# A change to a kernel

A Trainium2 kernel in raw Bass. Each change is traced through the code before it is run; then its result is given, and at the end why.

## The inputs

From the reference program:

~~~python
kernel_name = 'mk_gps_d2_gnn_r32_60f088'
~~~

The reference program's inputs, by name, type and shape:

~~~text
x: float32 [3125, 256]
src: int32 [50000]
dst: int32 [50000]
edge_type_6: int32 [50000]
edge_weight: float32 [50000]
L0_gnn_W: float32 [4, 256, 64]
L0_gnn_bias: float32 [4, 64]
L0_gnn_ln1_g: float32 [4, 64]
L0_gnn_ln1_b: float32 [4, 64]
L0_gnn_ln2_g: float32 [256]
L0_gnn_ln2_b: float32 [256]
L0_mix_Wqkv: float32 [256, 768]
L0_mix_Wout: float32 [256, 256]
L0_mix_gamma: float32 [256]
L0_ffn_Wr: float32 [256, 8]
L0_ffn_br: float32 [8]
L0_ffn_W1: float32 [8, 256, 256]
L0_ffn_b1: float32 [8, 256]
L0_ffn_g1: float32 [8, 256]
L0_ffn_be1: float32 [8, 256]
L0_ffn_m1: float32 [8, 256]
L0_ffn_v1: float32 [8, 256]
L0_ffn_W2: float32 [8, 256, 256]
L0_ffn_b2: float32 [8, 256]
L0_ffn_g2: float32 [8, 256]
L0_ffn_be2: float32 [8, 256]
L0_ffn_m2: float32 [8, 256]
L0_ffn_v2: float32 [8, 256]
L0_ffn_Wo: float32 [8, 256, 256]
L0_ffn_bo: float32 [8, 256]
L1_gnn_W: float32 [6, 256, 256]
L1_gnn_b: float32 [6, 256]
L1_gnn_in_proj_w: float32 [768, 256]
L1_gnn_in_proj_b: float32 [768]
L1_gnn_attn_out_w: float32 [256, 256]
L1_gnn_attn_out_b: float32 [256]
L1_gnn_proj_w: float32 [256, 256]
L1_gnn_proj_b: float32 [256]
L1_mix_ln1_w: float32 [256]
L1_mix_ln1_b: float32 [256]
L1_mix_Wx: float32 [256, 256]
L1_mix_bx: float32 [256]
L1_mix_Wq: float32 [32, 32]
L1_mix_Wk: float32 [32, 32]
L1_mix_Wv: float32 [32, 32]
L1_mix_Wo: float32 [256, 256]
L1_mix_bo: float32 [256]
L1_mix_ln2_w: float32 [256]
L1_mix_ln2_b: float32 [256]
L1_mix_W1: float32 [1024, 256]
L1_mix_b1: float32 [1024]
L1_mix_W2: float32 [256, 1024]
L1_mix_b2: float32 [256]
L1_ffn_router_w: float32 [32, 256]
L1_ffn_router_b: float32 [32]
L1_ffn_W1: float32 [32, 256, 64]
L1_ffn_b1: float32 [32, 64]
L1_ffn_W2: float32 [32, 64, 256]
L1_ffn_b2: float32 [32, 256]
~~~

## The kernel

This version passes the check below. Parts that the changes do not touch are left out, as marked.

~~~python
from contextlib import ExitStack
import numpy as np
import concourse.bass as bass
from concourse import mybir
F32 = mybir.dt.float32
I32 = mybir.dt.int32
U32 = mybir.dt.uint32
ALU = mybir.AluOpType
ACT = mybir.ActivationFunctionType
AX = mybir.AxisListType
NODES = 3125
D = 256
P = 125
TILES = NODES // P
# ... lines 15 to 18 left out
EDGES = 50000
ETILES = EDGES // P
EB = 8
EROWS = 100
EBLK = ETILES // EROWS
REL = 6
# ... lines 25 to 29 left out
EXP = 32
EH = 64
# ... lines 32 to 38 stand in the diff
LOOK = 4
TURNS = ETILES // EB
def gps_two_layers(nc, A, out):
    ctx = ExitStack()
    with ctx:
        def sb(name, shape, dt=F32):
            return ctx.enter_context(nc.sbuf_tensor(name, shape, dt))
        def sem(name):
            return ctx.enter_context(nc.semaphore(name))
        def dram(name, shape, dt=F32):
            return nc.dram_tensor(name, shape, dt, kind="Internal").ap()
        ps = [ctx.enter_context(nc.psum_tensor(f"bank{i}", [128, 512], F32)) for i in range(8)]
# ... lines 51 to 54 left out
        rows = sb("rows", [P, TILES * D])
        ident = sb("ident", [128, 128])
# ... lines 57 to 63 left out
        gather_col = (src0.bitcast(I32), src1.bitcast(I32))
        zeros = sb("zeros", [128, D + 1])
# ... lines 66 to 72 stand in the diff
        class Counted:
            def __init__(self, handle, base):
                self.sem, self.base = handle, base
        counts = {}
        def counted(name, total):
            if name not in counts:
                counts[name] = [sem(name), 0]
            handle, base = counts[name]
            counts[name][1] += total
            return Counted(handle, base)
        class Carver:
            def __init__(self):
                self.at = 0
# ... lines 86 to 92 left out
        def phase_end(e, n):
            e.drain().then_inc(phase_done, 1)
            e.wait_ge(phase_done, engines * n)
        job_done = sem("job_done")
        def job_end(e, n):
            e.drain().then_inc(job_done, 1)
            e.wait_ge(job_done, 3 * n)
        def weave(e, step, first, turns, pieces):
            with e.Fori(0, turns) as k:
                for u in range(EB):
                    step(e, first + k, u)
                    for piece in pieces.get(u, ()):
                        piece(k)
        paces = {n: sem(f"pace_{n}") for n in ("act", "pool", "dve", "pe")}
        def own(e, name):
            e.sem_inc(paces[name], 1)
        def tiles(e, body, n=2):
            turns = TILES // n
            with e.Fori(0, turns) as k:
                for u in range(n):
                    body(n * k + u, u, k)
            for u in range(TILES % n):
                body(n * turns + u, u, turns)
        def tiles_lagged(e, ahead, behind):
            ahead(0, 0, 0)
            with e.Fori(0, TILES // 2) as k:
                ahead(2 * k + 1, 1, k)
                behind(2 * k, 0, k)
                ahead(2 * k + 2, 0, k + 1)
                behind(2 * k + 1, 1, k)
            behind(TILES - 1, 0, TILES // 2)
        def col(ap, i, n=1):
            return ap[:, bass.ds(i, n)]
        def cm(v):
            return v.rearrange("(c p) n -> p c n", p=128)
        def as3(ap, b):
            return ap.rearrange("p (a b) -> p a b", b=b)
        def over(ap, n):
            return ap.unsqueeze(2).broadcast_to([ap.shape[0], ap.shape[1], n])
        def row_of(v, n, parts=128):
            return v.rearrange("(a n) -> a n", a=1).broadcast_to([parts, n])
# ... lines 134 to 144 left out
        class Norm:
            def __init__(s, src, dst, affine, nb=5, turned=True):
                s.src, s.dst, s.affine, s.nb, s.make_turned = src, dst, affine, nb, turned
                s.stats_ready = counted("ln_stats_ready", 1)
                s.rstd_ready = counted("ln_rstd_ready", 1)
                if turned:
                    s.stage_ready = counted("ln_stage_ready", TILES)
                    s.turned = counted("ln_turned", TILES + nb)
                    s.turned_out = counted("ln_turned_out", TILES + nb)
                c = Carver()
                c.at = NORM_AT
                s.st = c(P, TILES * 6)
                s.a, s.b, s.q, s.mean, s.var, s.rstd = [c(P, TILES) for _ in range(6)]
                s.stage = as3(c(P, nb * D), D)
                c.at += 4 * max(0, affine - 1)
                s.gcol, s.bcol = c(128, 2), c(128, 2)
# ... lines 161 to 174 left out
            def turn(s, e, t, u):
                e.wait_ge(s.stage_ready.sem, s.stage_ready.base + t + 1)
                e.wait_ge(s.turned_out.sem, s.turned_out.base + t + 1)
                e.transpose(ps[u][:, 0:P], s.stage[:, u, 0:128], ident[0:P, 0:P])
                e.transpose(ps[u][:, P:2 * P], s.stage[:, u, 128:256], ident[0:P, 0:P]).then_inc(s.turned.sem, 1)
# ... lines 180 to 203 left out
            def tensor(s, e):
                e.sem_inc(s.turned.sem, s.nb)
                tiles(e, lambda t, u, k: s.turn(e, t, u), s.nb)
# ... lines 207 to 213 left out
            def woven_tensor(s, e, step, first):
                e.sem_inc(s.turned.sem, s.nb)
                weave(e, step, first, TILES // s.nb, {2 * b + 1: [lambda k, b=b: s.turn(e, s.nb * k + b, b)] for b in range(s.nb)})
                s.turn(e, TILES - 1, 0)
            def woven_scalar(s, e, step, first):
                e.sem_inc(s.turned_out.sem, s.nb)
                weave(e, step, first, TILES // s.nb, {2 * b + 1: [lambda k, b=b: s.move(e, s.nb * k + b, b)] for b in range(s.nb)})
# ... lines 221 to 234 stand in the diff
                s.pick = as3(c(P, EB * P), P)
                s.sums = as3(c(P, EB * (D + 1)), D + 1)
                s.same = c(P, P)
                s.junk = c(P, P)
                s.count = c(P, 1)
                s.move = c(P, 1)
                s.gather_index = c(P, EB, I32)
                s.scatter_index = c(P, EB, I32)
                assert c.at <= JOBS_AT
# ... lines 244 to 248 left out
            def sync_turns(s, e, first, last):
                with e.Fori(first, last) as i:
                    for h in range(2):
                        e.wait_ge(s.picked.sem, s.picked.base + (i - 1) * EB + (h + 1) * (EB // 2))
                        s.sync_load(e, i, h)
            def pick_tile(s, e, i, u):
                n = i * EB + u
                if u % (EB // 2) == 0:
                    half = s.keys_loaded[u // (EB // 2)]
                    e.wait_ge(half.sem, half.base + 16 * (i + 1))
# ... lines 259 to 261 left out
                if s.la == 0:
                    e.tensor_scalar(s.pick[:, u, :], keys, col(key_col[0], n), col(weight_col, n),
                                    ALU.is_equal, ALU.mult)
# ... lines 265 to 271 stand in the diff
                e.drain()
                e.tensor_scalar(s.move, s.count, 1.0, col(spare_gap[s.la], n), ALU.min, ALU.mult)
                e.drain()
# ... lines 275 to 281 stand in the diff
                s.pick_tile(e, i + (u + LOOK) // EB, (u + LOOK) % EB)
            def vector_end(s, e):
# ... lines 284 to 295 stand in the diff
                e.indirect_dma_start(out=s.got[:, u, 0:D], out_offset=None, in_=s.table[:, :],
# ... lines 297 to 312 stand in the diff
            def gpsimd_step(s, e, i, u):
                s.scatter(e, i, u)
                s.gather(e, i + (u + LOOK) // EB, (u + LOOK) % EB)
            def gpsimd_end(s, e):
                for u in range(EB):
# ... lines 318 to 325 stand in the diff
                n = i * EB + u
                e.wait_ge(s.picked.sem, s.picked.base + n + 1)
                e.wait_ge(s.gathered[u].sem, s.gathered[u].base + 16 * (i + 1))
                e.wait_ge(s.sums_out.sem, s.sums_out.base + n + 1)
# ... lines 330 to 344 stand in the diff
                s.used = counted("prj_used", TILES + 2)
                s.w = weights
                c = Carver()
                c.at = at
                s.stage = as3(c(P, 2 * D), D)
                s.lt = c(128, 2 * 2 * P).rearrange("p (u c n) -> p u c n", u=2, c=2)
                s.end = c.at
# ... lines 352 to 361 left out
            def turn(s, e, t, u):
                e.wait_ge(s.staged.sem, s.staged.base + t + 1)
                e.wait_ge(s.moved.sem, s.moved.base + t + 1)
                e.transpose(ps[u][:, 0:P], s.stage[:, u, 0:128], ident[0:P, 0:P])
                e.transpose(ps[u][:, P:2 * P], s.stage[:, u, 128:256], ident[0:P, 0:P]).then_inc(s.turned.sem, 1)
            def multiply(s, e, t, u):
                e.wait_ge(s.moved.sem, s.moved.base + t + 3)
                e.wait_ge(s.used.sem, s.used.base + t + 1)
                for c in range(2):
                    mm = e.matmul(ps[2 + u][0:P, 0:D], s.lt[:, u, c, :], s.w[:, c, :],
                                  start=(c == 0), stop=(c == 1))
                mm.then_inc(s.product.sem, 1)
            def move(s, e, t, u):
# ... lines 375 to 384 stand in the diff
            def out(s, u):
                return ps[2 + u][0:P, 0:D]
            def woven_tensor(s, e, step, first):
                e.sem_inc(s.turned.sem, 2)
# ... lines 389 to 405 left out
        class Attend:
            def __init__(s, at, scale, wqkv, bias, w_out):
# ... lines 408 to 522 left out
            def woven_vector(s, e, step, first, maxed):
# ... lines 524 to 552 left out
                def spread(t, u, k):
# ... lines 554 to 605 left out
        c.at = JOBS_AT
# ... lines 607 to 613 left out
        prj0 = Project(att0.m, att0.end)
        c.at = prj0.end
# ... lines 616 to 638 stand in the diff
            y = rows[:, lo * D:hi * D]
            mean, rs = (over(z[:, lo * heads:hi * heads], w) for z in (g_mean, g_rs))
# ... lines 641 to 664 left out
        gsem = {x: sem(f"gate_{x}") for x in ("lt_ready", "logits", "shifted", "exp")}
# ... lines 666 to 670 left out
        RW = REL * (D + 1)
# ... lines 672 to 681 stand in the diff
        c.at = at
# ... lines 683 to 691 left out
        scores = c(P, REL * REL * HEADS)
# ... lines 693 to 701 stand in the diff
        w_qkv1 = as3(c(128, 2 * 768), 768)
# ... lines 703 to 708 left out
        c.at = prj3.end
# ... lines 710 to 713 left out
        mlp_hidden_at = c.at
# ... lines 715 to 721 stand in the diff
        w_ao = as3(c(128, 2 * D), D)
        w_pr = as3(c(128, 2 * D), D)
        prj1.w, prj2.w = w_ao, w_pr
# ... lines 725 to 729 left out
        c.at = mlp_weights_at
# ... lines 731 to 734 left out
        assert c.at <= att1.m_at
        c.at = mlp_hidden_at
# ... lines 737 to 743 stand in the diff
        b_1 = c(128, 16)
# ... lines 745 to 763 stand in the diff
        ohT = rows[0:EXP, 0:NODES]
# ... lines 765 to 768 left out
        PRJ3_AT = ATT1_AT + TILES // 2
        LN4_AT = PRJ3_AT + TILES // 4
# ... lines 771 to 777 stand in the diff
        @block.sync
        def _(sp):
            sp.dma_start(as3(x_cur[:, :], D), A["x"].rearrange("(t p) d -> p t d", p=P)).then_inc(x_loaded, 16)
            for r, n in enumerate(("src", "dst", "edge_type_6")):
                sp.dma_start(as3(raw_i[r], P), A[n].rearrange("(a q j) -> q a j", q=EROWS, j=P)).then_inc(edge_loaded, 16)
            sp.dma_start(as3(raw_w, P), A["edge_weight"].rearrange("(a q j) -> q a j", q=EROWS, j=P)).then_inc(edge_loaded, 16)
            sp.wait_ge(edge_ready, 1)
            for la, k in enumerate((src_f, key1_f)):
                sp.dma_start(key_row[la].rearrange("(a q j) -> q a j", q=EROWS, j=P), as3(k, P)).then_inc(rows_written, 16)
            sp.wait_ge(rows_written, 32)
            phase_end(sp, 1)
# ... lines 789 to 795 stand in the diff
                msg[0].sync_load(sp, 0, h)
# ... lines 797 to 813 stand in the diff
            sp.dma_start(w_r[:, :, :], cm(A["L0_ffn_Wr"])).then_inc(ffn0_loaded, 16)
# ... lines 815 to 820 stand in the diff
                    sp.wait_ge(we_used, 2 * k + u + 1)
# ... lines 822 to 825 left out
            sp.dma_start(ln[3].gcol, A["mix1_ln1_w"]).then_inc(mix1_loaded, 16)
            sp.dma_start(ln[3].bcol, A["mix1_ln1_b"]).then_inc(mix1_loaded, 16)
            sp.dma_start(ln[4].gcol, A["mix1_ln2_w"]).then_inc(mix1_loaded, 16)
# ... lines 829 to 847 left out
            sp.dma_start(w_m1[:, :, :], cm(A["mix1_W1_T"])).then_inc(mlp_loaded, 16)
# ... lines 849 to 865 stand in the diff
            tiles(sp, load_rel)
            phase_end(sp, 12)
            sp.dma_start(w_ao[:, :, :], cm(A["gnn1_ao_T"])).then_inc(prj_loaded, 16)
            sp.dma_start(w_pr[:, :, :], cm(A["gnn1_pr_T"])).then_inc(prj_loaded, 16)
# ... lines 870 to 883 stand in the diff
            sp.dma_start(out.rearrange("(t p) d -> p t d", p=P), as3(x_cur[:, :], D)).then_inc(out_written, 16)
            sp.wait_ge(out_written, 16)
        @block.gpsimd
        def _(pool):
# ... lines 888 to 907 left out
            weave(pool, msg[0].gpsimd_step, NORM0_AT, TURNS - 1 - NORM0_AT, {})
# ... lines 909 to 922 stand in the diff
            pool.drain().then_inc(gparts, 1)
# ... lines 924 to 952 left out
            pool.sem_inc(asem["agg_free"], 1)
            def rel_sum(t, u, k):
                pool.wait_ge(rel_agg_loaded, 32 * (t + 1))
                pool.wait_ge(asem["turned"], t + 1)
                pool.tensor_tensor(agsum[:, :, :], ag1[:, 0, :, 0:D], ag1[:, 1, :, 0:D], ALU.add)
                pool.tensor_tensor(counts7[:, 0:REL].unsqueeze(2), ag1[:, 0, :, D:D + 1], ag1[:, 1, :, D:D + 1], ALU.add)
                pool.drain().then_inc(asem["summed"], 1)
                pool.sem_inc(asem["agg_free"], 1)
            def rel_prod(t, u, k):
                pool.wait_ge(asem["qkv_out"], REL * (t + 3))
                for i, r in enumerate(POOL_RELS):
                    pool.wait_ge(asem["pool_prod_used"], len(POOL_RELS) * t + i + 1)
                    pool.tensor_tensor(as3(pprod[:, i % 2, :], D), QK[:, u, r:r + 1, 0:D].broadcast_to([P, REL, D]),
                                       QK[:, u, :, D:2 * D], ALU.mult).then_inc(asem["pool_prod"], 1)
# ... lines 967 to 972 left out
            ln[5].gpsimd(pool)
# ... lines 974 to 979 stand in the diff
        @block.scalar
        def _(act):
# ... lines 982 to 996 left out
                act.wait_ge(gsem["logits"], t + 1)
                own(act, "act")
                act.activation(ltg[:, u, :, :], xnT[:, :, bass.ds(t * P, P)], ACT.Copy).then_inc(gsem["lt_ready"], 1)
# ... lines 1000 to 1004 left out
            with act.Fori(0, MOE // 2) as k:
                for u in range(2):
                    with act.Fori(0, CHUNKS) as c_:
                        ex = 2 * k + u
                        g = ex * CHUNKS + c_
                        for layer in range(2):
                            dst = (h1, h2)[layer]
                            for j in range(4):
                                h, oc = j // 2, j % 2
# ... lines 1014 to 1035 left out
            def gelu(c_, j):
                h, oc = j // 8, j % 8
                off, n = HALVES[h]
                act.wait_ge(m1_mm, c_ * 16 + j + 1)
                act.activation(m_h[:, oc, off:off + n], ps[j % 4][:, 0:n], ACT.Gelu,
                               bias=b_m1[:, oc:oc + 1]).then_inc(m1_out, 1)
            with act.Fori(0, CHUNKS) as c_:
                for at, units, _ in MLP_PLAN:
# ... lines 1044 to 1059 stand in the diff
            phase_end(act, 11)
            act.sem_inc(asem["qkv_out"], 2 * REL)
            def rel_move(t, u, k):
                act.wait_ge(asem["turned"], t + 2)
                for b in range(3):
                    act.activation(aT[:, 4 * b:4 * b + 4, :], as3(ps[b][:, 0:4 * P], P), ACT.Copy).then_inc(asem["moved"], 1)
# ... lines 1066 to 1068 left out
                act.drain().then_inc(asem["moved"], 1)
# ... lines 1070 to 1097 left out
            def ro_fill(t, u, k):
# ... lines 1099 to 1111 stand in the diff
                for j in range(32):
# ... lines 1113 to 1119 left out
        def _(pe):
# ... lines 1121 to 1131 left out
            job_end(pe, 1)
# ... lines 1133 to 1139 stand in the diff
            pe.wait_ge(bn_ready, 1)
            pe.sem_inc(gsem["logits"], 2)
            def logits(t, u, k):
                pe.wait_ge(gsem["lt_ready"], t + 1)
# ... lines 1144 to 1146 left out
                mm.then_inc(gsem["logits"], 1)
# ... lines 1148 to 1150 left out
            with pe.Fori(0, MOE // 2) as k:
                for u in range(2):
                    pe.wait_ge(we_loaded[u], 48 * (k + 1))
                    own(pe, "pe")
                    with pe.Fori(0, CHUNKS) as c_:
                        g = (2 * k + u) * CHUNKS + c_
                        for layer in range(2):
                            for j in range(4):
                                h, oc = j // 2, j % 2
# ... lines 1160 to 1200 left out
            def hidden(c_, j):
                h, oc = j // 8, j % 8
# ... lines 1203 to 1208 left out
            def output(c_, i):
# ... lines 1210 to 1214 left out
                mm.then_inc(m2_mm, 1)
            with pe.Fori(0, CHUNKS) as c_:
                for at, units, y in MLP_PLAN:
                    step(pe, MLP_AT + MLP_TURNS * c_ + at // EB, at % EB)
                    for j in units:
# ... lines 1220 to 1237 stand in the diff
                                   start=(oc == 0), stop=(oc == 1))
            mm.then_inc(asem["fold"], 1)
            phase_end(pe, 11)
            pe.sem_inc(asem["turned"], 1)
            def rel_turn(t, u, k):
                pe.wait_ge(asem["summed"], t + 1)
# ... lines 1244 to 1248 left out
                pe.transpose(ps[7][0:REL + 1, 0:P], counts7, ident[0:P, 0:P]).then_inc(asem["turned"], 1)
            def rel_qkv(t, u, k):
                for r in range(REL):
                    pe.wait_ge(asem["moved"], 4 * t + 4)
# ... lines 1253 to 1268 left out
            ln[5].tensor(pe)
# ... lines 1270 to 1288 stand in the diff
                    h, pc = j // 16, j % 16
# ... lines 1290 to 1305 left out
        def _(v):
# ... lines 1307 to 1349 left out
            add_mix0(TILES - 1)
# ... lines 1351 to 1357 stand in the diff
                v.tensor_tensor(col(rows, t * D, D), prjg.out(u), gnn_rows[:, 0, :], ALU.add)
                v.drain().then_inc(prjg.used.sem, 1)
# ... lines 1360 to 1384 left out
            for i in (0, 1):
                b_, g_, be_, m_, _ = (bnp[:, 5 * i + q, :] for q in range(5))
# ... lines 1387 to 1393 left out
            v.wait_ge(gsem["logits"], TILES + 2)
# ... lines 1395 to 1461 left out
            def add_mlp(c_, i):
# ... lines 1463 to 1465 left out
                v.drain().then_inc(m2_out, 1)
# ... lines 1467 to 1470 left out
            with v.Fori(0, CHUNKS) as c_:
                for n, (at, _, _) in enumerate(MLP_PLAN):
# ... lines 1473 to 1478 stand in the diff
            v.tensor_copy(row_mask, ident[0:REL + 1, 0:REL])
# ... lines 1480 to 1543 left out
            v.wait_ge(ffn1_loaded, 96)
# ... lines 1545 to 1567 stand in the diff
                v.drain()
# ... lines 1569 to 1584 left out
def kernel(**inputs):
# ... lines 1586 to 1590 left out
    def cols(v):
# ... lines 1592 to 1627 left out
~~~

## The check

Each version is built for the chip and then run in the instruction-level simulator with its race detector on. The run must end, and the outputs must be finite and agree with the reference within bounds. A version can fail by a data race, a semaphore race, a deadlock, NaN or inf, wrong values, a read of memory that it has not written, or a refusal by the build. The simulator fills memory that was never written with NaN and refuses most reads of bytes that still belong to an earlier tile.

## Change 1, to the kernel above

~~~diff
--- before.py
+++ after.py
@@ -32,7 +32,7 @@
 HID = 1024
 EPS = 1e-5
 BN_EPS = 1e-3
-TABLES = 2
+TABLES = (4, 2)
 AGG_ROWS = (3328, 18944)
 WIDTH = (D, D + 1)
 SEGS = (NODES, REL * NODES)
@@ -66,7 +66,7 @@
         ARENA = 24300
         arena = sb("arena", [128, ARENA])
         xn_table = dram("xn_table", [NODES, D])
-        agg = [[dram(f"agg{la}_{k}", [AGG_ROWS[la], WIDTH[la]]) for k in range(TABLES)] for la in range(2)]
+        agg = [[dram(f"agg{la}_{k}", [AGG_ROWS[la], WIDTH[la]]) for k in range(TABLES[la])] for la in range(2)]
         key_row = [dram(f"key_row{la}", [EDGES]) for la in range(2)]
         JOBS_AT = 6400
         NORM_AT = ARENA - 1600
@@ -221,14 +221,14 @@
                 s.move(e, TILES - 1, 0)
         class Messages:
             def __init__(s, la, table):
-                s.la, s.table, s.width = la, table, WIDTH[la]
+                s.la, s.table, s.width, s.tables = la, table, WIDTH[la], TABLES[la]
                 s.keys_loaded = [counted(f"msg_keys_loaded{h}", 16 * TURNS) for h in range(2)]
                 s.picked = counted("msg_picked", ETILES)
                 s.merged = counted("msg_merged", ETILES + EB)
                 s.sums_out = counted("msg_sums_out", ETILES + 2)
-                s.retired = counted("msg_retired", ETILES + 6)
                 s.gathered = [counted(f"msg_gathered{u}", 16 * TURNS) for u in range(EB)]
-                s.scattered = [counted(f"msg_scattered{k}", 32 + 16 * (ETILES // TABLES)) for k in range(TABLES)]
+                s.lag = EB // s.tables
+                s.scattered = [counted(f"msg_scattered{k}", 16 * (s.lag + ETILES // s.tables)) for k in range(s.tables)]
                 c = Carver()
                 s.keys = c(128, EB * P)
                 s.got = as3(c(P, EB * (D + 1)), D + 1)
@@ -265,7 +265,7 @@
                 else:
                     e.tensor_scalar(s.pick[:, u, :], keys, col(key_col[1], n), None, ALU.is_equal)
                 e.drain()
-                e.wait_ge(s.retired.sem, s.retired.base + n + 1)
+                s.buffer_landed(e, i, u)
                 e.tensor_tensor_reduce(out=s.junk, in0=s.same, in1=earlier[:, :], scale=1.0, scalar=0.0,
                                        op0=ALU.mult, op1=ALU.add, accum_out=s.count)
                 e.tensor_copy(s.gather_index[:, u:u + 1], col(gather_col[s.la], n))
@@ -275,7 +275,7 @@
                 e.tensor_tensor(s.scatter_index[:, u:u + 1], s.move, col(key_col[s.la], n), ALU.add)
                 e.drain().then_inc(s.picked.sem, 1)
             def vector_start(s, e):
-                e.sem_inc(s.retired.sem, 6)
+                s.cleared(e)
                 for u in range(LOOK):
                     s.pick_tile(e, 0, u)
             def vector_step(s, e, i, u):
@@ -284,12 +284,18 @@
                 for u in range(EB - LOOK):
                     s.vector_step(e, TURNS - 1, u)
             def clear(s, e):
-                for k in range(TABLES):
-                    half = AGG_ROWS[s.la] // 2
-                    for h in range(2):
-                        e.dma_start(agg[s.la][k][h * half:(h + 1) * half, :].rearrange("(p a) d -> p a d", p=128),
-                                    zeros[:, 0:s.width].unsqueeze(1).broadcast_to([128, half // 128, s.width])
+                part = AGG_ROWS[s.la] // s.lag
+                for k in range(s.tables):
+                    for h in range(s.lag):
+                        e.dma_start(agg[s.la][k][h * part:(h + 1) * part, :].rearrange("(p a) d -> p a d", p=128),
+                                    zeros[:, 0:s.width].unsqueeze(1).broadcast_to([128, part // 128, s.width])
                                     ).then_inc(s.scattered[k].sem, 16)
+            def cleared(s, e):
+                for k in range(s.tables):
+                    e.wait_ge(s.scattered[k].sem, s.scattered[k].base + 16 * s.lag)
+            def buffer_landed(s, e, i, u):
+                table = s.scattered[u % s.tables]
+                e.wait_ge(table.sem, table.base + 16 * (i * s.lag + u // s.tables + 1))
             def gather(s, e, i, u):
                 e.wait_ge(s.picked.sem, s.picked.base + i * EB + u + 1)
                 own(e, "pool")
@@ -297,16 +303,17 @@
                                      in_offset=bass.IndirectOffsetOnAxis(ap=s.gather_index[:, u:u + 1], axis=0)
                                      ).then_inc(s.gathered[u].sem, 16)
             def scatter(s, e, i, u):
-                table = s.scattered[u % TABLES]
+                table = s.scattered[u % s.tables]
                 e.wait_ge(s.sums_out.sem, s.sums_out.base + i * EB + u + 3)
-                e.wait_ge(table.sem, table.base + 32 + 16 * (i * (EB // TABLES) + u // TABLES))
-                e.sem_inc(s.retired.sem, 1)
-                e.indirect_dma_start(out=agg[s.la][u % TABLES][:, :], in_=s.sums[:, u, 0:s.width], in_offset=None,
+                e.wait_ge(table.sem, table.base + 16 * (i * s.lag + u // s.tables + s.lag))
+                own(e, "pool")
+                e.indirect_dma_start(out=agg[s.la][u % s.tables][:, :], in_=s.sums[:, u, 0:s.width], in_offset=None,
                                      out_offset=bass.IndirectOffsetOnAxis(ap=s.scatter_index[:, u:u + 1], axis=0),
                                      compute_op=ALU.add).then_inc(table.sem, 16)
             def gpsimd_start(s, e):
                 e.memset(s.got[:, :, D:D + 1], 1.0)
                 e.drain()
+                s.cleared(e)
                 e.wait_ge(table_written, 16 * (s.la + 1))
                 for u in range(LOOK):
                     s.gather(e, 0, u)
@@ -318,8 +325,8 @@
                     s.scatter(e, TURNS - 1, u)
                     if u < EB - LOOK:
                         s.gather(e, TURNS - 1, u + LOOK)
-                for k in range(TABLES):
-                    e.wait_ge(s.scattered[k].sem, s.scattered[k].base + 32 + 16 * (ETILES // TABLES))
+                for k in range(s.tables):
+                    e.wait_ge(s.scattered[k].sem, s.scattered[k].base + 16 * (s.lag + ETILES // s.tables))
             def tensor_start(s, e):
                 e.sem_inc(s.merged.sem, EB)
             def tensor_step(s, e, i, u):
@@ -330,15 +337,16 @@
                 e.matmul(ps[4 + u % 2][0:P, 0:s.width], s.pick[:, u, :], s.got[:, u, 0:s.width],
                          start=True, stop=True).then_inc(s.merged.sem, 1)
             def scalar_start(s, e):
+                s.cleared(e)
                 e.sem_inc(s.sums_out.sem, 2)
             def scalar_step(s, e, i, u):
                 n = i * EB + u
                 e.wait_ge(s.merged.sem, s.merged.base + n + EB + 1)
-                e.wait_ge(s.retired.sem, s.retired.base + n + 1)
+                s.buffer_landed(e, i, u)
                 e.activation(s.sums[:, u, 0:s.width], ps[4 + u % 2][0:P, 0:s.width], ACT.Copy).then_inc(s.sums_out.sem, 1)
         class Project:
-            def __init__(s, weights, at=0):
-                s.staged = counted("prj_staged", TILES)
+            def __init__(s, weights, at=0, staged=True):
+                s.staged = counted("prj_staged", TILES if staged else 0)
                 s.turned = counted("prj_turned", TILES + 2)
                 s.moved = counted("prj_moved", TILES + 2)
                 s.product = counted("prj_product", TILES + 2)
@@ -375,10 +383,10 @@
                 e.wait_ge(s.turned.sem, s.turned.base + t + 3)
                 e.wait_ge(s.product.sem, s.product.base + t + 1)
                 e.activation(s.lt[:, u, :, :], as3(ps[u][:, 0:2 * P], P), ACT.Copy).then_inc(s.moved.sem, 1)
-            def tensor(s, e):
+            def tensor(s, e, turn=None):
                 e.sem_inc(s.turned.sem, 2)
                 e.sem_inc(s.product.sem, 2)
-                tiles_lagged(e, lambda t, u, k: s.turn(e, t, u), lambda t, u, k: s.multiply(e, t, u))
+                tiles_lagged(e, turn or (lambda t, u, k: s.turn(e, t, u)), lambda t, u, k: s.multiply(e, t, u))
             def scalar(s, e):
                 e.sem_inc(s.moved.sem, 2)
                 tiles(e, lambda t, u, k: s.move(e, t, u))
@@ -616,23 +624,26 @@
         m0_st = c(P, TILES * 6)
         m0_a, m0_b, m0_q, m0_mean, m0_var, m0_rstd = [c(P, TILES) for _ in range(6)]
         m0_stats, m0_root = sem("mix0_stats"), sem("mix0_root")
+        mix0_end = c.at
         assert c.at <= NORM_AT
         msg = [Messages(0, xn_table), Messages(1, xn_table)]
-        prjg = Project(None, 0)
+        prjg = Project(None, 0, staged=False)
         c = Carver()
-        c.at = prjg.end
+        c.at = mix0_end
         w_gnn0 = as3(c(128, 2 * D), D)
         prjg.w = w_gnn0
         gnn_rows = as3(c(P, 5 * D), D)
-        ag0 = c(P, 4 * D).rearrange("p (u k d) -> p u k d", u=2, k=2)
+        assert c.at <= NORM_AT
+        c.at = prjg.end
+        ag0 = c(P, 2 * TABLES[0] * D).rearrange("p (u k d) -> p u k d", u=2, k=TABLES[0])
         NG = TILES * HEADS
         g_st = c(P, NG * 6)
         g_a, g_b, g_q, g_mean, g_var, g_rs = [c(P, NG) for _ in range(6)]
         g_half = c(P, NG)
+        assert c.at <= mix0_end
         DVE_TILES = 17
         gnn0_loaded = sem("gnn0_loaded")
         agg0_loaded = [sem(f"agg0_loaded{u}") for u in range(2)]
-        agg0_free = sem("agg0_free")
         gvar, grstd, gparts = sem("gnn0_var"), sem("gnn0_rstd"), sem("gnn0_parts")
         def gnn0_norm(e, which, lo, hi, heads):
             w = D // heads
@@ -672,10 +683,13 @@
         QW = 3 * D
         c = Carver()
         xnT_flat = xnT[:, :, :].rearrange("p c n -> p (c n)")
+        c.at = ARENA - 2 * 2 * QW
         w_rq = [as3(xnT_flat[:, r * 2 * QW:(r + 1) * 2 * QW] if r < 4 else c(128, 2 * QW), QW) for r in range(REL)]
+        c.at = 0
         b_all = edge_cols[0:REL + 1, 0:QW]
         row_mask = c(REL + 1, REL)
         at = c.at
+        c.at = JOBS_AT
         w_relT = as3(c(128, 2 * RD), RD)
         w_in = as3(c(128, 2 * QW), QW)
         b_relT = as3(c(128, 2 * REL), REL)
@@ -693,9 +707,10 @@
         sc24 = c(P, REL * HEADS)
         pbar = c(P, REL * HEADS)
         vsum = c(P, D)
+        assert c.at <= ARENA - 2 * 2 * QW
         POOL_RELS = (2, 3, 4, 5)
         rel_agg_loaded = sem("rel_agg_loaded")
-        asem = {x: sem(f"relatt_{x}") for x in ("w", "fold", "fold_out", "consts", "agg_free", "summed", "turned", "moved",
+        asem = {x: sem(f"relatt_{x}") for x in ("w", "b", "fold", "fold_out", "consts", "agg_free", "summed", "turned", "moved",
                                                 "qkv", "qkv_out", "attended", "pool_prod", "pool_prod_used", "shifted", "exp")}
         c = Carver()
         c.at = JOBS_AT
@@ -715,7 +730,7 @@
         attended1 = sem("attended1")
         mix1_loaded, blk_cleared, blk_loaded, fold_mm, fold_out, bias_mm = (sem(f"mix1_{n}") for n in (
             "loaded", "blk_cleared", "blk_loaded", "fold_mm", "fold_out", "bias_mm"))
-        prj1 = Project(None, 0)
+        prj1 = Project(None, NORM_AT - 5000)
         prj2 = Project(None, prj1.end)
         c = Carver()
         c.at = prj2.end
@@ -737,7 +752,7 @@
         m_h = as3(c(128, 8 * CHUNK), CHUNK)
         m_o = p3_tmp
         assert c.at <= NORM_AT
-        mlp_loaded, m1_mm, m1_out, m2_mm, m2_out = (sem(f"mlp_{n}") for n in ("loaded", "m1_mm", "m1_out", "m2_mm", "m2_out"))
+        mlp_loaded, mlp_ended, m1_mm, m1_out, m2_mm, m2_out = (sem(f"mlp_{n}") for n in ("loaded", "ended", "m1_mm", "m1_out", "m2_mm", "m2_out"))
         c = Carver()
         w_1 = as3(c(128, 2 * EXP * EH), EXP * EH)
         w_2 = as3(c(128, 16 * D), D)
@@ -745,19 +760,22 @@
         w_ro = as3(c(128, 2 * EXP), EXP)
         b_ro = c(P, EXP)
         b_2 = c(EXP, D)
+        assert c.at <= NORM_AT - 5000
         e_col = c(128, 16)
         e_col_i = c(128, 16, I32)
         iota32 = c(P, EXP)
         iota32_i = c(P, EXP, I32)
+        ro_l, ro_c = [c(P, TILES * EXP) for _ in range(2)]
+        ro_m, ro_f = [c(P, TILES) for _ in range(2)]
+        e_number, e_number_i = c(EXP, 1), c(EXP, 1, I32)
+        ones_ro = c(P, 128)
         lt_ro = c(128, 4 * P).rearrange("p (u c n) -> p u c n", u=2, c=2)
-        ro_l = as3(c(P, 2 * EXP), EXP)
-        ro_m = as3(c(P, 2 * 8), 8)
-        ro_i = as3(c(P, 2 * 8, U32), 8)
-        ro_f = c(P, 2)
-        ro_h = as3(c(P, 2 * EXP), EXP)
         e_h = as3(c(128, 16 * CHUNK), CHUNK)
         ffn1_loaded = sem("ffn1_loaded")
-        rsem = {x: sem(f"route_{x}") for x in ("consts", "cols", "lt_ready", "logits", "ready", "turned", "copied")}
+        rsem = {x: sem(f"route_{x}") for x in ("consts", "lt_ready", "logits", "diagonal", "spread", "copied", "numbers")}
+        RO_BANK = 16
+        ro_diag = rows[:, NODES:2 * NODES]
+        RO_PIECES = [(at, min(512, NODES - at)) for at in range(0, NODES, 512)]
         x_mm, x_relu, x_masked, x_y, x_yout = (sem(f"moe1_{n}") for n in ("unit", "relu", "masked", "y", "y_out"))
         e_hot = c(EXP, CHUNK)
         idxT = xn_whole[:, 0:NODES]
@@ -771,7 +789,8 @@
         MLP_AT = LN4_AT + TILES // 4
         MLP_TURNS = 3
         MLP_END = MLP_AT + MLP_TURNS * CHUNKS
-        assert MLP_END < TURNS
+        FOLD_AT = MLP_END + 1
+        assert FOLD_AT + 2 < TURNS
         MLP_OUTPUT = {9: 0, 12: 1, 17: 2, 19: 3, 21: 4}
         MLP_PLAN = [(n, (n,) if n < 16 else (), MLP_OUTPUT.get(n)) for n in range(MLP_TURNS * EB)]
         block = ctx.enter_context(nc.Block())
@@ -789,7 +808,11 @@
             sp.dma_start(w_qkv0[:, :, :], cm(A["L0_mix_Wqkv"])).then_inc(mix0_loaded, 16)
             sp.dma_start(w_out0[:, :, :], cm(A["L0_mix_Wout"])).then_inc(mix0_loaded, 16)
             sp.dma_start(gamma0, row_of(A["L0_mix_gamma"], D, P)).then_inc(mix0_loaded, 16)
+            sp.dma_start(w_gnn0[:, :, :], cm(A["gnn0_W"])).then_inc(gnn0_loaded, 16)
+            for i, n in enumerate(("L0_gnn_bias", "L0_gnn_ln1_g", "L0_gnn_ln1_b", "L0_gnn_ln2_g", "L0_gnn_ln2_b")):
+                sp.dma_start(gnn_rows[:, i, :], row_of(A[n], D, P)).then_inc(gnn0_loaded, 16)
             sp.wait_ge(mix0_loaded, 48)
+            sp.wait_ge(gnn0_loaded, 96)
             phase_end(sp, 2)
             sp.dma_start(xn_table.rearrange("(t p) d -> p t d", p=P), as3(xn[:, :], D)).then_inc(table_written, 16)
             for h in range(2):
@@ -797,17 +820,12 @@
             msg[0].sync_turns(sp, 1, TURNS)
             sp.wait_ge(table_written, 16)
             phase_end(sp, 3)
-            sp.dma_start(w_gnn0[:, :, :], cm(A["gnn0_W"])).then_inc(gnn0_loaded, 16)
-            for i, n in enumerate(("L0_gnn_bias", "L0_gnn_ln1_g", "L0_gnn_ln1_b", "L0_gnn_ln2_g", "L0_gnn_ln2_b")):
-                sp.dma_start(gnn_rows[:, i, :], row_of(A[n], D, P)).then_inc(gnn0_loaded, 16)
             def load_agg(t, u, k):
-                sp.wait_ge(agg0_free, t + 1)
-                for tb in range(TABLES):
+                sp.wait_ge(prjg.turned.sem, prjg.turned.base + t + 1)
+                for tb in range(TABLES[0]):
                     sp.dma_start(ag0[:, u, tb, :], agg[0][tb][bass.ds(t * P, P), :]).then_inc(agg0_loaded[u], 16)
             tiles(sp, load_agg)
-            sp.wait_ge(gnn0_loaded, 96)
             phase_end(sp, 4)
-            phase_end(sp, 5)
             for i, n in enumerate(("L0_ffn_b1", "L0_ffn_g1", "L0_ffn_be1", "L0_ffn_m1", "L0_ffn_v1",
                                    "L0_ffn_b2", "L0_ffn_g2", "L0_ffn_be2", "L0_ffn_m2", "L0_ffn_v2")):
                 sp.dma_start(bnp[:, i, :], A[n]).then_inc(ffn0_loaded, 16)
@@ -815,6 +833,7 @@
             sp.dma_start(br_row, row_of(A["L0_ffn_br"], MOE, P)).then_inc(ffn0_loaded, 16)
             sp.dma_start(bo_rows.rearrange("p e d -> p (e d)"), row_of(A["L0_ffn_bo"], MOE * D, P)).then_inc(ffn0_loaded, 16)
             sp.wait_ge(ffn0_loaded, 13 * 16)
+            phase_end(sp, 5)
             phase_end(sp, 6)
             with sp.Fori(0, MOE // 2) as k:
                 for u in range(2):
@@ -849,17 +868,19 @@
             sp.dma_start(w_m2[:, :, :], A["mix1_W2_T"].rearrange("(c p) n -> p c n", p=128)).then_inc(mlp_loaded, 16)
             sp.dma_start(b_m1, A["mix1_b1"]).then_inc(mlp_loaded, 16)
             sp.dma_start(b_m2, row_of(A["L1_mix_b2"], D, P)).then_inc(mlp_loaded, 16)
-            msg[1].sync_turns(sp, PRJ3_AT + 1, TURNS)
-            phase_end(sp, 10)
+            msg[1].sync_turns(sp, PRJ3_AT + 1, MLP_END + 1)
+            sp.wait_ge(mlp_ended, 1)
             sp.dma_start(w_relT[:, :, :], cm(A["gnn1_W_T"])).then_inc(asem["w"], 16)
             sp.dma_start(w_in[:, :, :], cm(A["gnn1_in_T"])).then_inc(asem["w"], 16)
             sp.dma_start(b_relT[:, :, :], cm(A["gnn1_b_T"])).then_inc(asem["w"], 16)
-            sp.dma_start(b_all[REL:REL + 1, :], row_of(A["L1_gnn_in_proj_b"], QW, 1)).then_inc(asem["w"], 16)
-            sp.wait_ge(asem["w"], 64)
+            msg[1].sync_turns(sp, MLP_END + 1, TURNS)
+            phase_end(sp, 10)
+            sp.dma_start(b_all[REL:REL + 1, :], row_of(A["L1_gnn_in_proj_b"], QW, 1)).then_inc(asem["b"], 16)
+            sp.wait_ge(asem["b"], 16)
             phase_end(sp, 11)
             def load_rel(t, u, k):
                 sp.wait_ge(asem["agg_free"], t + 1)
-                for tb in range(TABLES):
+                for tb in range(TABLES[1]):
                     sp.dma_start(ag1[:, tb, :, :], agg[1][tb][0:REL * NODES, :]
                                  .rearrange("(r n) d -> n r d", r=REL)[bass.ds(t * P, P), :, :]
                                  ).then_inc(rel_agg_loaded, 16)
@@ -870,14 +891,14 @@
             sp.dma_start(b_ao, row_of(A["L1_gnn_attn_out_b"], D, P)).then_inc(prj_loaded, 16)
             sp.dma_start(b_pr, row_of(A["L1_gnn_proj_b"], D, P)).then_inc(prj_loaded, 16)
             sp.wait_ge(prj_loaded, 64)
-            phase_end(sp, 13)
-            phase_end(sp, 14)
-            phase_end(sp, 15)
             for d_, n in ((w_1, cm(A["ffn1_W1"])), (w_2, A["ffn1_W2"].rearrange("(c p) n -> p c n", p=128)), (w_ro, cm(A["ffn1_router_T"]))):
                 sp.dma_start(d_[:, :, :], n).then_inc(ffn1_loaded, 16)
             sp.dma_start(b_1, A["ffn1_b1"]).then_inc(ffn1_loaded, 16)
             sp.dma_start(b_ro, row_of(A["L1_ffn_router_b"], EXP, P)).then_inc(ffn1_loaded, 16)
             sp.dma_start(b_2, A["L1_ffn_b2"]).then_inc(ffn1_loaded, 16)
+            phase_end(sp, 13)
+            phase_end(sp, 14)
+            phase_end(sp, 15)
             sp.wait_ge(ffn1_loaded, 96)
             phase_end(sp, 16)
             phase_end(sp, 17)
@@ -909,14 +930,7 @@
             msg[0].gpsimd_end(pool)
             phase_end(pool, 3)
             pool.memset(g_half, -0.5)
-            pool.sem_inc(agg0_free, 2)
-            def add_tables(t, u, k):
-                pool.wait_ge(agg0_loaded[u], 32 * (k + 1))
-                pool.wait_ge(prjg.turned.sem, prjg.turned.base + t + 1)
-                pool.tensor_tensor(prjg.stage[:, u, :], ag0[:, u, 0, :], ag0[:, u, 1, :], ALU.add).then_inc(prjg.staged.sem, 1)
-                pool.wait_ge(prjg.staged.sem, prjg.staged.base + t + 1)
-                pool.sem_inc(agg0_free, 1)
-            tiles(pool, add_tables)
+            pool.drain()
             pool.wait_ge(gvar, 1)
             pool.tensor_tensor(g_rs, g_var, g_half, ALU.pow).then_inc(grstd, 1)
             gnn0_norm(pool, 1, DVE_TILES, TILES, HEADS)
@@ -974,6 +988,8 @@
             phase_end(pool, 15)
             pool.iota(e_col_i, [[2, 16]], base=0, channel_multiplier=0)
             pool.iota(iota32_i, [[1, EXP]], base=0, channel_multiplier=0)
+            pool.iota(e_number_i, [[0, 1]], base=0, channel_multiplier=1)
+            pool.memset(ones_ro, 1.0)
             pool.drain().then_inc(rsem["consts"], 1)
             phase_end(pool, 16)
             phase_end(pool, 17)
@@ -1044,16 +1060,20 @@
                     step(act, MLP_AT + MLP_TURNS * c_ + at // EB, at % EB)
                     for j in units:
                         gelu(c_, j)
-            weave(act, step, MLP_END, TURNS - MLP_END, {})
+            job_end(act, 6)
+            weave(act, step, MLP_END, 1, {})
+            act.sem_inc(asem["fold_out"], 2)
+            for i in range(2 * REL):
+                step(act, FOLD_AT + i // EB, i % EB)
+                r, ic = i // 2, i % 2
+                act.wait_ge(asem["fold"], i + 1)
+                act.activation(w_rq[r][:, ic, 0:512], ps[2 * (i % 2)][:, :], ACT.Copy)
+                act.activation(w_rq[r][:, ic, 512:QW], ps[2 * (i % 2) + 1][:, 0:D], ACT.Copy).then_inc(asem["fold_out"], 1)
+            for u in range(2 * REL % EB, EB):
+                step(act, FOLD_AT + 1, u)
+            weave(act, step, FOLD_AT + 2, TURNS - FOLD_AT - 2, {})
             act.preload_act_table(ACT.Exp)
             phase_end(act, 10)
-            act.sem_inc(asem["fold_out"], 2)
-            for r in range(REL):
-                for ic in range(2):
-                    i = 2 * r + ic
-                    act.wait_ge(asem["fold"], i + 1)
-                    act.activation(w_rq[r][:, ic, 0:512], ps[2 * (i % 2)][:, :], ACT.Copy)
-                    act.activation(w_rq[r][:, ic, 512:QW], ps[2 * (i % 2) + 1][:, 0:D], ACT.Copy).then_inc(asem["fold_out"], 1)
             act.wait_ge(asem["fold"], 2 * REL + 1)
             act.activation(b_all[0:REL, 0:512], ps[4][0:REL, :], ACT.Copy)
             act.activation(b_all[0:REL, 512:QW], ps[5][0:REL, 0:D], ACT.Copy)
@@ -1099,13 +1119,11 @@
                 act.wait_ge(rsem["logits"], t + 1)
                 own(act, "act")
                 act.activation(lt_ro[:, u, :, :], xnT[:, :, bass.ds(t * P, P)], ACT.Copy).then_inc(rsem["lt_ready"], 1)
-            def ro_copy(t, u, k):
-                act.wait_ge(rsem["turned"], t + 1)
-                own(act, "act")
-                act.activation(ohT[:, bass.ds(t * P, P)], ps[2 + u][0:EXP, 0:P], ACT.Copy)
-                act.activation(idxT[:, bass.ds(t * P, P)], ps[4 + u][:, 0:P], ACT.Copy).then_inc(rsem["copied"], 1)
-            act.sem_inc(rsem["copied"], 2)
-            tiles_lagged(act, ro_fill, ro_copy)
+            tiles(act, ro_fill)
+            for i, (at, n) in enumerate(RO_PIECES):
+                act.wait_ge(rsem["spread"], i + 1)
+                act.activation(idxT[:, at:at + n], ps[i][:, 0:n], ACT.Copy)
+            act.drain().then_inc(rsem["numbers"], 1)
             phase_end(act, 16)
             act.sem_inc(x_relu, 4)
             with act.Fori(0, CHUNKS) as c_:
@@ -1133,7 +1151,15 @@
             prj0.woven_tensor(pe, msg[0].tensor_step, PRJ0_AT)
             weave(pe, msg[0].tensor_step, NORM0_AT, TURNS - NORM0_AT, {})
             phase_end(pe, 3)
-            prjg.tensor(pe)
+            def turn_tables(t, u, k):
+                pe.wait_ge(agg0_loaded[u], 16 * TABLES[0] * (k + 1))
+                pe.wait_ge(prjg.moved.sem, prjg.moved.base + t + 1)
+                for c_ in range(2):
+                    for tb in range(TABLES[0]):
+                        mm = pe.matmul(ps[u][:, c_ * P:(c_ + 1) * P], ag0[:, u, tb, c_ * 128:(c_ + 1) * 128],
+                                       ident[0:P, 0:P], start=(tb == 0), stop=(tb == TABLES[0] - 1), skip_group_check=True)
+                mm.then_inc(prjg.turned.sem, 1)
+            prjg.tensor(pe, turn_tables)
             phase_end(pe, 4)
             ln[1].tensor(pe)
             phase_end(pe, 5)
@@ -1220,18 +1246,23 @@
                         hidden(c_, j)
                     if y is not None:
                         output(c_, y)
-            weave(pe, step, MLP_END, TURNS - MLP_END, {})
+            job_end(pe, 6)
+            pe.sem_inc(mlp_ended, 1)
+            weave(pe, step, MLP_END, 1, {})
+            pe.wait_ge(asem["w"], 48)
+            for i in range(2 * REL):
+                step(pe, FOLD_AT + i // EB, i % EB)
+                r, ic = i // 2, i % 2
+                pe.wait_ge(asem["fold_out"], i + 1)
+                for lo, hi, b in ((0, 512, 2 * (i % 2)), (512, QW, 2 * (i % 2) + 1)):
+                    for oc in range(2):
+                        mm = pe.matmul(ps[b][:, 0:hi - lo], w_relT[:, oc, r * D + ic * 128:r * D + (ic + 1) * 128],
+                                       w_in[:, oc, lo:hi], start=(oc == 0), stop=(oc == 1))
+                mm.then_inc(asem["fold"], 1)
+            for u in range(2 * REL % EB, EB):
+                step(pe, FOLD_AT + 1, u)
+            weave(pe, step, FOLD_AT + 2, TURNS - FOLD_AT - 2, {})
             phase_end(pe, 10)
-            pe.wait_ge(asem["w"], 64)
-            for r in range(REL):
-                for ic in range(2):
-                    i = 2 * r + ic
-                    pe.wait_ge(asem["fold_out"], i + 1)
-                    for lo, hi, b in ((0, 512, 2 * (i % 2)), (512, QW, 2 * (i % 2) + 1)):
-                        for oc in range(2):
-                            mm = pe.matmul(ps[b][:, 0:hi - lo], w_relT[:, oc, r * D + ic * 128:r * D + (ic + 1) * 128],
-                                           w_in[:, oc, lo:hi], start=(oc == 0), stop=(oc == 1))
-                    mm.then_inc(asem["fold"], 1)
             for lo, hi, b in ((0, 512, 4), (512, QW, 5)):
                 for oc in range(2):
                     mm = pe.matmul(ps[b][0:REL, 0:hi - lo], b_relT[:, oc, :], w_in[:, oc, lo:hi],
@@ -1270,19 +1301,20 @@
             phase_end(pe, 15)
             pe.wait_ge(ffn1_loaded, 96)
             pe.sem_inc(rsem["logits"], 2)
-            def ro_logits(t, u, k):
+            def ro_logits(bank, t, u):
                 pe.wait_ge(rsem["lt_ready"], t + 1)
-                pe.wait_ge(rsem["ready"], t + 1)
                 for c_ in range(2):
-                    mm = pe.matmul(ps[u][0:P, 0:EXP], lt_ro[:, u, c_, :], w_ro[:, c_, :], start=(c_ == 0), stop=(c_ == 1))
+                    mm = pe.matmul(col(ps[bank][0:P, :], (t - bank * RO_BANK) * EXP, EXP), lt_ro[:, u, c_, :], w_ro[:, c_, :],
+                                   start=(c_ == 0), stop=(c_ == 1), skip_group_check=True)
                 mm.then_inc(rsem["logits"], 1)
-            def ro_turn(t, u, k):
-                pe.wait_ge(rsem["ready"], t + 3)
-                pe.wait_ge(rsem["copied"], t + 1)
-                pe.transpose(ps[2 + u][0:EXP, 0:P], ro_h[:, u, :], ident[0:P, 0:P])
-                pe.matmul(ps[4 + u][:, 0:P], ro_f[:, u:u + 1].broadcast_to([P, 128]), ident[0:P, 0:P],
-                          start=True, stop=True).then_inc(rsem["turned"], 1)
-            tiles_lagged(pe, ro_logits, ro_turn)
+            for bank, first, last in ((0, 0, RO_BANK), (1, RO_BANK, TILES)):
+                with pe.Fori(0, (last - first) // 2) as k:
+                    for u in range(2):
+                        ro_logits(bank, first + 2 * k + u, u)
+            ro_logits(1, TILES - 1, 0)
+            pe.wait_ge(rsem["diagonal"], 1)
+            for i, (at, n) in enumerate(RO_PIECES):
+                pe.matmul(ps[i][:, 0:n], ones_ro, ro_diag[:, at:at + n], start=True, stop=True).then_inc(rsem["spread"], 1)
             phase_end(pe, 16)
             with pe.Fori(0, CHUNKS) as c_:
                 for j in range(32):
@@ -1351,7 +1383,6 @@
             weave(v, step, NORM0_AT + TILES // 2, TURNS - 1 - NORM0_AT - TILES // 2, {})
             msg[0].vector_end(v)
             phase_end(v, 3)
-            v.wait_ge(gnn0_loaded, 96)
             v.sem_inc(prjg.used.sem, 2)
             def gnn0_rows(t, u, k):
                 v.wait_ge(prjg.product.sem, prjg.product.base + t + 3)
@@ -1473,6 +1504,7 @@
                     step(v, MLP_AT + MLP_TURNS * c_ + at // EB, at % EB)
                     if n and MLP_PLAN[n - 1][2] is not None:
                         add_mlp(c_, MLP_PLAN[n - 1][2])
+            job_end(v, 6)
             weave(v, step, MLP_END, TURNS - 1 - MLP_END, {})
             msg[1].vector_end(v)
             phase_end(v, 10)
@@ -1545,23 +1577,32 @@
             v.wait_ge(rsem["consts"], 1)
             v.tensor_copy(e_col, e_col_i)
             v.tensor_copy(iota32, iota32_i)
+            v.tensor_copy(e_number, e_number_i)
             v.drain()
             v.tensor_scalar(e_col[EH:128, :], e_col[EH:128, :], 1.0, None, ALU.add)
-            v.sem_inc(rsem["ready"], 2)
-            def route(t, u, k):
-                v.wait_ge(rsem["logits"], t + 3)
-                v.wait_ge(rsem["copied"], t + 1)
-                v.tensor_tensor(ro_l[:, u, :], ps[u][0:P, 0:EXP], b_ro, ALU.add)
-                v.drain()
-                v.max(ro_m[:, u, :], ro_l[:, u, :])
-                v.drain()
-                v.max_index(ro_i[:, u, :], ro_m[:, u, :], ro_l[:, u, :])
-                v.drain()
-                v.tensor_copy(ro_f[:, u:u + 1], ro_i[:, u, 0:1])
-                v.drain()
-                v.tensor_scalar(ro_h[:, u, :], iota32, ro_f[:, u:u + 1], None, ALU.is_equal)
-                v.drain().then_inc(rsem["ready"], 1)
-            tiles(v, route)
+            v.tensor_scalar(iota32, iota32, -1.0, float(EXP), ALU.mult, ALU.add)
+            v.drain()
+            v.wait_ge(rsem["logits"], TILES + 2)
+            l3, c3 = as3(ro_l, EXP), as3(ro_c, EXP)
+            for bank, first, last in ((0, 0, RO_BANK), (1, RO_BANK, TILES)):
+                n = last - first
+                v.tensor_tensor(l3[:, first:last, :], as3(ps[bank][0:P, 0:n * EXP], EXP),
+                                b_ro.unsqueeze(1).broadcast_to([P, n, EXP]), ALU.add)
+            v.drain()
+            v.tensor_reduce(ro_m, l3, AX.X, ALU.max)
+            v.drain()
+            v.tensor_tensor(c3, l3, over(ro_m, EXP), ALU.is_equal)
+            v.drain()
+            v.tensor_tensor(c3, c3, iota32.unsqueeze(1).broadcast_to([P, TILES, EXP]), ALU.mult)
+            v.drain()
+            v.tensor_reduce(ro_f, c3, AX.X, ALU.max)
+            v.drain()
+            v.tensor_scalar(ro_f, ro_f, -1.0, float(EXP), ALU.mult, ALU.add)
+            v.drain()
+            v.tensor_tensor(as3(ro_diag, P), ident[0:P, 0:P].unsqueeze(1).broadcast_to([P, TILES, P]), over(ro_f, P), ALU.mult)
+            v.drain().then_inc(rsem["diagonal"], 1)
+            v.wait_ge(rsem["numbers"], 1)
+            v.tensor_scalar(ohT, idxT[0:EXP, :], e_number, None, ALU.is_equal)
             phase_end(v, 16)
             v.sem_inc(x_yout, 5)
             with v.Fori(0, CHUNKS) as c_:
~~~

### Trace

1. The hunks in order.
   - `TABLES` becomes `(4, 2)`, and `agg[0]` gets four DRAM tables.
   - `Messages` drops `retired`, adds `lag` (2 and 4), and resizes the `scattered` counts. `clear`, `cleared`, `buffer_landed` and `scatter` follow, with `own` in `scatter`.
   - `Project` gets an optional `staged` and a `turn` argument.
   - `w_gnn0` and `gnn_rows` move to `mix0_end`. `ag0` widens, and the pool's `add_tables` becomes PE accumulation into `ps[0]`/`ps[1]`.
   - `w_rq[4:6]` goes to the arena's end, and `w_relT`, `w_in` and `b_relT` to `JOBS_AT`. The fold moves into phase 10 behind `job_end(…, 6)` and `mlp_ended`. `asem["b"]` is new.
   - `prj1` moves to `NORM_AT - 5000`.
   - The ffn0 and ffn1 loads are issued earlier.
   - Routing becomes batched: logits in banks 0 and 1, `ro_diag`, seven spread pieces, `e_number`.

2. Clearing shapes. Layer 0: part = 3328/2 = 1664 = 128·13. Layer 1: 18944/4 = 4736 = 128·37. Both divide, and each table receives 16·lag increments: 32 and 64.

3. Does `buffer_landed` mean that the old slot's scatter landed? Tile (i,u) reuses the slot of tile n-8. On its table, clear gives lag units and the tile n-8 scatter is number (i-1)·lag + u//tables + 1, so the sum is i·lag + u//tables + 1. That is exactly the wait.
   - Layer 0, i=1, u=5: 16·(2+1+1)=64, which is 32 for clear plus scatters u=1 and u=5 of turn 0.
   - Last turn, i=49, u=7: 16·(98+1+1)=1600 of 1632.
   - Layer 1's bases for k=0,1 are 1632, reached after `gpsimd_end` waits 16·(2+100).

4. Can different increments meet one of these waits? For i=0 the value is at most 16·lag, and below 16·lag partial clears could reach it. `vector_start`, `scalar_start` and `gpsimd_start` first run `cleared`, which needs every clear of every table. Later, `scatter` waits 16·(i·lag + u//tables + lag), so one accumulate per table is in flight. The Trainium skill's DMA page warns that two DMAs sharing a semaphore can fill each other's count; that is avoided here.

5. What did `retired` also order? Pick n-1 used to wait for scatter n-7 to be issued, hence for matmul n-8, and so ordered the overwrite of `s.pick[:, u, :]`. The new wait at pick n-1 proves only scatter n-9. The `pick` write precedes `buffer_landed`. `tensor_start` still seeds `merged` with EB, which serves a waiter on `merged.base + n + 1`; no printed line waits so. Lines 259 to 261, directly before the write, are left out, so this stays open without evidence of a fault. `gather_index`, `scatter_index` and `sums` are written after `buffer_landed`, and scatter n-8 landed implies its matmul and gather did.

6. Table accumulation in prjg. `load_agg` waits `turned ≥ t+1` with a seed of 2: tiles 0 and 1 pass, and tile 2 needs turn 0. PE waits `16*4*(k+1)`: 64 for t=0; t=24 has u=0, k=12, so 832 = 13·64. The `ps[u]` reuse waits on `moved`. Each matmul has K=125, a 128-column stationary operand and N=125, giving [128,125]. Group c=0 ends before the c=1 `start` clears bits in that bank, so the cleared bits do no harm.
   - `staged` adds 0 to the base, and no printed line increments it for prjg.
   - The pool's removed waits covered stage and ag0, and the one on `staged` also the earlier memset of `g_half`. The added `pool.drain()` orders `g_half` before its read.

7. Space for gnn0. prjg ends at 512+500=1012 and ag0 at 3060; the rest is asserted to stay below `mix0_end`. `w_gnn0` is loaded after phase 1 and awaited (96) before `phase_end(sp, 2)`, so removing the vector's wait is covered. Its 1792 words are asserted below `NORM_AT`, clear of msg, att0, prj0 and Norm.

8. The ffn0 loads now overlap phase 5, where PE runs only `ln[1]`. The carving of `bnp` and the others is left out; phase 4 is closed, so only Norm's region or other phase 5 buffers could clash.

9. Fold in phase 10: does sync starve the picks? Before `job_end(v, 6)` the last step (MLP_END-1, 7) picks (MLP_END, 3). Keys through turn MLP_END are loaded by `sync_turns(…, MLP_END + 1)`, whose waits need only picks of MLP_END-1. Then PE increments `mlp_ended`, sync issues the weights and resumes. No cycle forms.
   - Steps: weave turn MLP_END; i=0..7 at FOLD_AT; 8..11 at FOLD_AT+1; u=4..7 finish it; the rest from FOLD_AT+2. This matches on PE and ACT.
   - Fold banks 0–3 alternate by `fold_out` seeded 2; message matmuls use 4 and 5.
   - The job number 6 requires five earlier jobs, whose lines are mostly left out.

10. Fold buffers. `w_rq[0:4]` takes 6144 words of `xnT` (6250), which the MLP has finished with after `job_end`. `w_rq[4:6]` is 21228–24300, exactly `ARENA`, over Norm space whose ln[4] precedes the MLP. `w_relT` 6400–9472, `w_in` to 11008, `b_relT` to 11020, written after `mlp_ended`. `row_mask` at 0 is written after phase 10. `b_all` over `edge_cols` is loaded after phase 10 and awaited by `asem["b"]`. PE's wait of 48 covers its three loads.

11. Late layout. `w_1`…`b_2` total 4096+4096+16+64+32+256=8560, asserted below 17700, so early loading misses prj1, prj2 and Norm. Relational buffers retire in phase 12. The new scratch is first written after phase 15.

12. Routing. Bank 0 holds t=0..15 (512 columns); bank 1 t=16..23 plus 24 (288). `lt_ro` reuse: ACT waits `logits ≥ t+1` with seed 2. The vector waits 27 = 25+2 before reading. Ties: the max of 32-index gives the first index, as `max_index` did. `ro_diag` covers `rows` 3125–6250 of 6400, and `ohT` covers columns below 3125.
   - `diagonal` follows the vector's reads, so spread may overwrite banks 0 and 1. `ones_ro` reaches PE through `consts` then `diagonal`. Six pieces of 512 and one of 53 fill banks 0–6.
   - ACT fills `idxT`, `numbers` comes from its drain, and the vector's compare has both operands at partition 0. Each dependent vector pair has a drain between.

13. Weighing: every printed count closes. The riskiest access is the four-table reuse of `sums` and `scatter_index`, closed by `e.wait_ge(table.sem, table.base + 16 * (i * s.lag + u // s.tables + 1))`. The residue is the unseen order of the `pick` overwrite and the ffn0 placement, which would show as a data race. The forecast is a pass.

Verdict before the run: it passes the check (chance of passing: 75 in 100).

### Result

The version passed the check.

## Why change 1 passed

A near version failed with a data race:

~~~text
RaceCondition: Single-core race (core 0)
WRITE(arena) without proper synchronization with prior op READ(arena) that updates msg_scattered0 to 48, but this WRITE only waited on msg_scattered0 >= 32.
Prior Instruction I-469 :  PL DMACopy out=[dt.float32@agg0_0_set:[[256, 3328], [1, 256]]] in=[dt.float32@arena_set+4056:[[24300, 125], [1, 256]], dt.int32@arena_set+6372:[[24300, 125], [1, 1]], R[Pool_last_index_467]] queue=qPoolDynamic mode=Copy oob_is_err=True cce_op=AluOpType.add single_packet=False ant_dge_precooked=False  update:S[msg_scattered0]+=16
[cut]
~~~

From that version to this one (the hunks that bear on the fault; 5 others are left out):

~~~diff
--- before.py
+++ after.py
@@ -266,5 +266,5 @@
                     e.tensor_scalar(s.pick[:, u, :], keys, col(key_col[1], n), None, ALU.is_equal)
                 e.drain()
-                e.wait_ge(s.retired.sem, s.retired.base + n + 1)
+                s.buffer_landed(e, i, u)
                 e.tensor_tensor_reduce(out=s.junk, in0=s.same, in1=earlier[:, :], scale=1.0, scalar=0.0,
                                        op0=ALU.mult, op1=ALU.add, accum_out=s.count)
@@ -276,5 +276,5 @@
                 e.drain().then_inc(s.picked.sem, 1)
             def vector_start(s, e):
-                e.sem_inc(s.retired.sem, 6)
+                s.cleared(e)
                 for u in range(LOOK):
                     s.pick_tile(e, 0, u)
@@ -285,10 +285,16 @@
                     s.vector_step(e, TURNS - 1, u)
             def clear(s, e):
+                part = AGG_ROWS[s.la] // s.lag
                 for k in range(s.tables):
-                    half = AGG_ROWS[s.la] // 2
-                    for h in range(2):
-                        e.dma_start(agg[s.la][k][h * half:(h + 1) * half, :].rearrange("(p a) d -> p a d", p=128),
-                                    zeros[:, 0:s.width].unsqueeze(1).broadcast_to([128, half // 128, s.width])
+                    for h in range(s.lag):
+                        e.dma_start(agg[s.la][k][h * part:(h + 1) * part, :].rearrange("(p a) d -> p a d", p=128),
+                                    zeros[:, 0:s.width].unsqueeze(1).broadcast_to([128, part // 128, s.width])
                                     ).then_inc(s.scattered[k].sem, 16)
+            def cleared(s, e):
+                for k in range(s.tables):
+                    e.wait_ge(s.scattered[k].sem, s.scattered[k].base + 16 * s.lag)
+            def buffer_landed(s, e, i, u):
+                table = s.scattered[u % s.tables]
+                e.wait_ge(table.sem, table.base + 16 * (i * s.lag + u // s.tables + 1))
             def gather(s, e, i, u):
                 e.wait_ge(s.picked.sem, s.picked.base + i * EB + u + 1)
@@ -300,6 +306,6 @@
                 table = s.scattered[u % s.tables]
                 e.wait_ge(s.sums_out.sem, s.sums_out.base + i * EB + u + 3)
-                e.wait_ge(table.sem, table.base + 32 + 16 * (i * (EB // s.tables) + u // s.tables))
-                e.sem_inc(s.retired.sem, 1)
+                e.wait_ge(table.sem, table.base + 16 * (i * s.lag + u // s.tables + s.lag))
+                own(e, "pool")
                 e.indirect_dma_start(out=agg[s.la][u % s.tables][:, :], in_=s.sums[:, u, 0:s.width], in_offset=None,
                                      out_offset=bass.IndirectOffsetOnAxis(ap=s.scatter_index[:, u:u + 1], axis=0),
@@ -331,13 +338,14 @@
                          start=True, stop=True).then_inc(s.merged.sem, 1)
             def scalar_start(s, e):
+                s.cleared(e)
                 e.sem_inc(s.sums_out.sem, 2)
             def scalar_step(s, e, i, u):
                 n = i * EB + u
                 e.wait_ge(s.merged.sem, s.merged.base + n + EB + 1)
-                e.wait_ge(s.retired.sem, s.retired.base + n + 1)
+                s.buffer_landed(e, i, u)
                 e.activation(s.sums[:, u, 0:s.width], ps[4 + u % 2][0:P, 0:s.width], ACT.Copy).then_inc(s.sums_out.sem, 1)
         class Project:
-            def __init__(s, weights, at=0):
-                s.staged = counted("prj_staged", TILES)
+            def __init__(s, weights, at=0, staged=True):
+                s.staged = counted("prj_staged", TILES if staged else 0)
                 s.turned = counted("prj_turned", TILES + 2)
                 s.moved = counted("prj_moved", TILES + 2)
~~~

The easiest place to break is the reuse of a `sums` and `scatter_index` slot: tile n takes the slot of tile n-8, whose accumulating DMA may still be reading it. `buffer_landed` waits for that scatter itself. Layer 0, tile 8: 16·(2+0+1)=48, that is 32 for the clears and 16 for scatter 0.

The near version inferred it through `retired`, seeded with 6. Tile 8 needed 9, so the pool need only have passed the waits of scatters 0, 1 and 2, since `e.sem_inc(s.retired.sem, 1)` stands after the table wait and before the DMA. With two tables, scatter 2 shares table 0 and waits for 48, which proves scatter 0 landed; that protected the original kernel. With four tables the next scatter on table 0 is tile 4, so the chain proves only the clears, 32.

The message says just this: I-469's read brings `msg_scattered0` to 48, the write waited for 32. Its operands, `arena_set+4056` and `+6372`, recount as slot 0 of `sums` and `scatter_index`. The write is not named; likely it is the scalar `e.activation(s.sums[:, u, ...` or the vector write of `scatter_index`.

The rule, from the message and the skill's DMA page: a wait for less than the full completion count does not show that a DMA is done with its buffer.

The trace in hindsight. The forecast was right. Step 3 decided it: its wait equals the count at which tile n-8's scatter has landed, and 64, 1600 and 1632 recount.

One false step: step 10 says `w_rq[4:6]` at 21228–24300 lies "over Norm space". `NORM_AT` is 24300-1600=22700, so 1472 of its 3072 words lie below Norm. The printed `job_end(act, 6)` stands before those writes, after the MLP.

Steps 5, 8 and 9 leaned on left-out lines: the order of the `pick` overwrite, the carving of `bnp`, and the five earlier jobs. The pass settles those doubts for the simulator; on a chip they are not run.

To carry over. When a change adds tables or queues to a rotation, recount any wait that infers a DMA's completion from later issues, since its reach depends on the number of tables. Check that the wait, itself or through its chain, proves the very DMA that last read the slot, at its full count.
